# A change to a kernel

A Trainium2 kernel in raw Bass. Each change is traced through the code before it is run; then its result is given, and at the end why.

## The inputs

From the reference program:

~~~python
kernel_name = 'mk_prb_d2_jaxref_r8_7fa0b8'
~~~

The reference program's inputs, by name, type and shape:

~~~text
L0_attn_x: float32 [8, 512, 128]
L0_attn_Wk: float32 [128, 128]
L0_attn_Wq: float32 [128, 128]
L0_attn_Wv: float32 [128, 128]
L0_attn_Wo: float32 [128, 128]
L0_attn_bo: float32 [128]
L0_attn_kln_w: float32 [8]
L0_attn_kln_b: float32 [8]
L0_attn_qln_w: float32 [8]
L0_attn_qln_b: float32 [8]
L0_ffn_norm_gamma: float32 [128]
L0_ffn_slot_norm_gamma: float32 [128]
L0_ffn_slot_embeds: float32 [8, 64, 128]
L0_ffn_w1: float32 [8, 128, 512]
L0_ffn_b1: float32 [8, 512]
L0_ffn_w2: float32 [8, 512, 128]
L0_ffn_b2: float32 [8, 128]
L1_attn_w_q12: float32 [128, 256]
L1_attn_w_k12: float32 [128, 256]
L1_attn_w_v: float32 [128, 128]
L1_attn_lambda_q1: float32 [128]
L1_attn_lambda_k1: float32 [128]
L1_attn_lambda_q2: float32 [128]
L1_attn_lambda_k2: float32 [128]
L1_ffn_ln1_weight: float32 [128]
L1_ffn_ln1_bias: float32 [128]
L1_ffn_ln2_weight: float32 [128]
L1_ffn_ln2_bias: float32 [128]
L1_ffn_qkv_weight: float32 [256, 128]
L1_ffn_proj_weight: float32 [128, 128]
L1_ffn_router_weight: float32 [128, 8]
L1_ffn_moe_w1: float32 [8, 128, 512]
L1_ffn_moe_w2: float32 [8, 512, 128]
~~~

## The kernel

This version passes the check below. Parts that the changes do not touch are left out, as marked.

~~~python
from contextlib import ExitStack
import concourse.bass as bass
from concourse import mybir
ALU = mybir.AluOpType
ACT = mybir.ActivationFunctionType
F32 = mybir.dt.float32
F32R = mybir.dt.float32r
BF16 = mybir.dt.bfloat16
I32 = mybir.dt.int32
X = mybir.AxisListType.X
P = 128
B, T, D = 8, 512, 128
NT = T // P
TILES = B * NT
H, HD = 16, 8
ES, EXP, SLOTS = 512, 8, 64
HID = 512
NJ = HID // P
EPS = 1e-5
NEG = -1.0e30
BIG = 3.0e38
PT_AT = (0, T, 2 * T - P, 3 * T - 3 * P)
KV, S1 = 8, 8
NA = TILES // 2
A_TURN_BANKS = (0, 1, 6, 7)
RW = D + 1
CAP = 1280
class Chain:
    def __init__(self, eng, sem):
        self.eng, self.sem, self.start, self.n, self.it, self.per = eng, sem, 0, 0, 0, 0
    def loop(self, it, per):
        self.start, self.n, self.it, self.per = self.start + self.n, 0, it, per
    def end_loop(self, times):
        assert self.n == self.per, (self.n, self.per)
        self.start, self.n, self.it, self.per = self.start + times * self.per, 0, 0, 0
    def link(self, ins):
        self.n += 1
        ins.then_inc(self.sem, 1)
        self.eng.wait_ge(self.sem, self.it * self.per + (self.start + self.n))
def at(half, par, per, n):
    return half * (2 * per) + (par * per + n)
G = 4
NG = H // G
SL = 32
class Rounds:
    def __init__(self, times, ahead, period, length, streams):
        items, self.early, self.period = [], set(), period
        for time, item in times:
            if time < ahead:
                time += length
                self.early.add(item)
            items.append((time, item))
        self.order = [item for _, item in sorted(items)]
        self.streams = {name: [x for x in self.order if belongs(x)] for name, belongs in streams.items()}
    def passed(self, stream, it, ahead, kind, g, i):
        item = (kind, g % self.period, i)
        names = self.streams[stream]
        back = ahead + g // self.period - (item in self.early)
        return it * len(names) + ((2 + back) * len(names) + names.index(item) + 1)
    def place_before(self, stream, item, step, first):
        names = self.streams[stream]
        n = names.index(item)
        if first:
            earlier = [x for x in names[n % step:n:step] if x in self.early]
            return (earlier[-1], False) if earlier else (None, False)
        if n >= step:
            return names[n - step], False
        return names[-1 - (len(names) - 1 - n) % step], True
    def value(self, stream, it, item, earlier):
        names = self.streams[stream]
        return it * len(names) + ((1 if earlier else 2) * len(names) + names.index(item) + 1)
class Skip:
    def __init__(self, rounds, eng, sem, stream, times=1):
        self.eng, self.sem, self.names, self.times = eng, sem, rounds.streams[stream], times
        self.early = rounds.early
        self.past(-len(self.names))
    def past(self, given):
        n = given
        while n < len(self.names) and (n < 0 or self.names[n] not in self.early):
            n += 1
        if n > given:
            if given > 0:
                self.eng.wait_ge(self.sem, self.times * (len(self.names) + given))
            self.eng.sem_inc(self.sem, self.times * (n - given))
    def after(self, item):
        self.past(self.names.index(item) + 1)
AHEAD = 16.2
PG = 2 * NG
def item_times():
    for g in range(PG):
        for i in range(8):
            yield 8 * g + i, ("q", g, i)
            yield 8 * g + i + 12.3, ("k", g, i)
        for kt in range(NT):
            yield 8 * g + 2 * kt + 14.9, ("m", g, kt)
            yield 8 * g + 2 * kt + 16.3, ("pv", g, kt)
        yield 8 * g - 11.2, ("K", g, 0)
        yield 8 * g - 4.8, ("Q", g, 0)
        yield 8 * g + 9.6, ("Z", g, 0)
        yield 8 * g + 22.4 + 16.3 - 15.5, ("O", g, 0)
        if g % NG == NG - 1:
            yield 8 * g + 24.0, ("A", g, 0)
            yield 8 * g + 28.0, ("W", g, 0)
B_ROUNDS = Rounds(item_times(), AHEAD, PG, 8 * PG, {
    "q": lambda x: x[0] == "q", "k": lambda x: x[0] == "k", "unit": lambda x: x[0] in "qk",
    "m": lambda x: x[0] == "m", "pv": lambda x: x[0] == "pv", "ot": lambda x: x[0] == "pv" and x[2] == NT - 1,
    "rows": lambda x: x[0] == "q" and x[2] == 7, "misc": lambda x: x[0] in "KQZOAW",
    "K0": lambda x: x[0] == "K" and x[1] % NG == 0, "K1": lambda x: x[0] == "K" and x[1] % NG == 1,
    "K2": lambda x: x[0] == "K" and x[1] % NG == 2, "K3": lambda x: x[0] == "K" and x[1] % NG == 3})
EARLY = B_ROUNDS.early
def pair_of_banks(unit):
    return B_ROUNDS.streams["unit"].index(unit) % 3
def c_item_times():
    for b in range(2):
        t0 = 8 * b
        yield t0 - 4.0, ("g", b, 0)
        yield t0 - 2.3, ("x", b, 0)
        for u in range(8):
            yield t0 + u, ("l", b, u)
            if u >= 4:
                yield t0 + u + 1.8, ("c", b, u)
            yield t0 + u + (2.4 if u < 4 else 3.1), ("u", b, u)
        yield t0 + 11.4, ("s", b, 0)
C_ROUNDS = Rounds(c_item_times(), 3.45, 2, 16, {
    "g": lambda x: x[0] == "g", "turn": lambda x: x[0] in "xu", "l": lambda x: x[0] == "l",
    "c": lambda x: x[0] == "c", "s": lambda x: x[0] == "s",
    "ta": lambda x: x[0] == "x" or (x[0] == "u" and x[2] < 4), "td": lambda x: x[0] == "u" and x[2] >= 4})
C_TURN_BANKS = (0, 1, 7)
LAMBDA_INIT = 0.8
DSCALE = float(D) ** -0.25
def d_item_times():
    for b in range(2):
        t0 = 8 * b
        yield t0 - 8.4, ("y", b, 0)
        yield t0 - 7.4, ("Y", b, 0)
        for m in range(4):
            yield t0 - 6.4 + m, ("P", b, m)
        yield t0 - 2.4, ("V", b, 0)
        for u in range(8):
            yield t0 + u, ("s", b, u)
        for t in range(NT):
            yield t0 + 2 * t + 2.95, ("c", b, t)
            yield t0 + 2 * t + 3.9, ("T", b, t)
            yield t0 + 2 * t + 5.6, ("w", b, t)
            yield t0 + 4.20 + 0.3 * t, ("gp", b, t)
            yield t0 + 8.80 + 0.45 * t, ("gv", b, t)
        yield t0 + 5.27, ("gm", b, 0)
        yield t0 + 6.10, ("ge", b, 0)
        yield t0 + 7.60, ("gs", b, 0)
        yield t0 + 10.60, ("gf", b, 0)
        yield t0 + 11.90, ("o", b, 0)
D_ROUNDS = Rounds(d_item_times(), 4.1, 2, 16, {
    "y": lambda x: x[0] == "y", "misc": lambda x: x[0] in "YPV", "s": lambda x: x[0] == "s",
    "c": lambda x: x[0] == "c", "T": lambda x: x[0] == "T", "w": lambda x: x[0] == "w", "o": lambda x: x[0] == "o"})
def g_item_times():
    for e in range(2):
        for c, (turn, hidden, output) in enumerate(((-2.5, 0, 2), (-1.5, 1, 4), (-0.8, 3, 5))):
            yield 6 * e + turn, ("t", e, c)
            yield 6 * e + hidden, ("h", e, c)
            yield 6 * e + output, ("y", e, c)
G_ROUNDS = Rounds(g_item_times(), 0, 2, 12, {
    "t": lambda x: x[0] == "t", "h": lambda x: x[0] == "h", "y": lambda x: x[0] == "y"})
FQ = 4
SEEN = ((0, 3, 4, 7), (1, 2, 5, 6))
def build(nc, x_in, wqkv_in, wo_in, bo_in, qlnw_in, qlnb_in, klnw_in, klnb_in, gam_in, sgam_in, slots_in,
# ... lines 166 to 168 left out
    with ctx:
        def sb(name, shape, dt=F32, at=None):
            return (at or ctx).enter_context(nc.sbuf_tensor(name, shape, dt))
        def sem(name):
            return ctx.enter_context(nc.semaphore(name))
        pair01 = [ctx.enter_context(nc.psum_tensor(f"banks{i}", [P, 2, 512], F32)) for i in range(4)]
        bank = [pair01[i // 2][:, i % 2, :] for i in range(8)]
# ... lines 176 to 185 left out
        eps = sb("eps", [P, 1])
        turns = sem("turns")
        s_x = [sem(f"x_in{c}") for c in range(4)]
        s_w = sem("weights_in")
# ... lines 190 to 211 left out
        memB = ctx.enter_context(ExitStack())
        Bm = lambda name, shape, dt=F32: sb("B_" + name, shape, dt, at=memB)
        identb = Bm("identb", [P, P], BF16)
        mask_q, mask_k = Bm("mask_q", [P, P], BF16), Bm("mask_k", [P, P])
# ... lines 216 to 226 left out
        orc = Bm("orc", [P, NT, G])
        atok = Bm("atok", [P, NT, D])
        aT = Bm("aT", [P, T])
        B_in, B_const = sem("B_ln_in"), sem("B_constants")
        B_ks, B_qs, B_v, B_bo = sem("B_k_split"), sem("B_q_split"), sem("B_v_padded"), sem("B_bo_added")
        B_mf, B_me = sem("B_misc_full"), sem("B_misc_empty")
        B_kp = [sem(f"B_kp{i}") for i in range(NG)]
        B_s1, B_mx, B_m = sem("B_scores_q"), sem("B_max"), sem("B_max_in_q")
        B_s2, B_ex = sem("B_scores_k"), sem("B_exp")
        B_md, B_pv, B_ot = sem("B_masked"), sem("B_pv"), sem("B_o_in_sbuf")
        B_end = sem("B_over")
        memB.close()
        memC = ctx.enter_context(ExitStack())
        C = lambda name, shape, dt=F32: sb("C_" + name, shape, dt, at=memC)
        ec = C("ec", [P, 4, 512])
        xc = C("xc", [P, NT, D])
        gam, sgam = C("gam", [P, D]), C("sgam", [P, D])
        se, sn = C("se", [P, 4, D]), C("sn", [P, 4, D])
        sns = C("sns", [P, 4, 3])
        snT = C("snT", [P, ES])
        xf = C("xf", [P, TILES + 2 * NT])
        xfa = C("xfa", [P, 3, TILES])
        xg = C("xg", [P, 2, NT, D])
        xgT = C("xgT", [P, 2, T])
        nmax = C("nmax", [P, 4])
        esum, ersum = C("esum", [P, 4]), C("ersum", [P, 4])
        disp = C("disp", [P, NT, ES])
        comb = C("comb", [P, 2, 4, T])
        slotsT = C("slotsT", [P, B, ES])
        w1, w2 = C("w1", [P, 2, HID]), C("w2", [P, 2, NJ, D])
        b1, b2 = C("b1", [P, EXP * NJ]), C("b2", [P, EXP])
        hT = C("hT", [P, NJ, 512])
        pair = C("pair", [P, B, P])
        csum, crs = C("csum", [P, TILES + 2 * NT]), C("crs", [P, TILES])
        eo = C("eo", [P, B, 4, D])
        cst = C("cst", [P, 2, 4, T])
        C_in = sem("C_weights_in")
        C_ss, C_sd, C_snp, C_sns = sem("C_sn_sq"), sem("C_sn_sd"), sem("C_snT_psum"), sem("C_snT_sbuf")
        C_sn = sem("C_sn_ready")
        C_xf = sem("C_xf_sd")
        C_xg = sem("C_xg_ready")
        C_tp, C_ta, C_td = sem("C_turned_in_psum"), sem("C_turned_act"), sem("C_turned_dve")
        C_lg, C_mx, C_ex, C_sc = sem("C_logits"), sem("C_max"), sem("C_exp"), sem("C_scaled")
        C_sp, C_ss2 = sem("C_slots_psum"), sem("C_slots_sbuf")
        C_w = [sem("C_w_even"), sem("C_w_odd")]
        C_cw = [sem("C_comb_stored_even"), sem("C_comb_stored_odd")]
        C_hp, C_hs = sem("C_hidden_psum"), sem("C_hidden_sbuf")
        C_ep, C_es = sem("C_expert_psum"), sem("C_expert_sbuf")
        C_pp, C_ps = sem("C_pair_psum"), sem("C_pair_sbuf")
        C_st, C_op, C_os = [sem("C_staged_even"), sem("C_staged_odd")], sem("C_out_psum"), sem("C_out_sbuf")
        C_crs = sem("C_sums_inverted")
        memC.close()
        comb_dram = nc.dram_tensor("comb_dram", (B, P, 4 * T), F32, kind="Internal").ap()
        memQ.close()
        memD = ctx.enter_context(ExitStack())
        Dm = lambda name, shape, dt=F32, at=memD: sb("D_" + name, shape, dt, at=at)
        y = Dm("y", [P, TILES + 2 * NT, D])
        ao = Dm("ao", [P, TILES, D])
        lnc = Dm("lnc", [P, 4])
        wproj, wr = Dm("wproj", [P, D]), Dm("wr", [P, EXP])
        od = Dm("od", [P, TILES, D])
        drs = Dm("drs", [P, TILES + 2 * NT])
        memD1 = ctx.enter_context(ExitStack())
        D1 = lambda name, shape, dt=F32: Dm(name, shape, dt, memD1)
        q1 = D1("q1", [P, TILES, 2 * D])
        wqkv1, wqk, wv = D1("wqkv1", [P, 2 * D]), D1("wqk", [P, 4 * D]), D1("wv", [P, D])
# ... lines 293 to 325 left out
        memF = ctx.enter_context(ExitStack())
        Fm = lambda name, shape, dt=F32: sb("F_" + name, shape, dt, at=memF)
        ha = Fm("ha", [P, TILES, D])
        aos = Fm("aos", [P, 2, NT, D])
# ... lines 330 to 354 left out
        CT = CAP // P
        CHUNKS = ((0, 4), (4, 4), (8, 2))
# ... lines 357 to 372 left out
        rows_dram = nc.dram_tensor("rows_dram", (EXP * CAP, RW), F32, kind="Internal").ap()
        y_dram = nc.dram_tensor("y_dram", (2 * B * T, D), F32, kind="Internal").ap()
        block = ctx.enter_context(nc.Block())
        @block.sync
        def _(sp):
# ... lines 378 to 388 left out
            def expert_weights(pr, par):
                sp.dma_start(w1[:, par, :], w1_in[bass.ds(pr * (2 * P) + par * P, P), :]).then_inc(C_w[par], 16)
                sp.dma_start(w2[:, par, :, :], w2_in[bass.ds(pr * (2 * HID) + par * HID, HID), :].rearrange(
                    "(j p) d -> p j d", p=P)).then_inc(C_w[par], 16)
            expert_weights(0, 0)
            expert_weights(0, 1)
            with sp.Fori(0, B // 2) as hb:
                for par in range(2):
                    sp.wait_ge(C_ta, C_ROUNDS.passed("ta", hb, False, "u", par, 3))
                    sp.dma_start(comb_dram[bass.ds(hb * 2 + par, 1)].squeeze(0),
                                 comb[:, par, :, :].rearrange("p m n -> p (m n)")).then_inc(C_cw[par], 16)
# ... lines 400 to 412 left out
            def spread_keys(it, first):
                skips = [Skip(B_ROUNDS, sp, B_kp[g], f"K{g}", 64) for g in range(NG)] if first else None
                for item in B_ROUNDS.streams["misc"]:
                    kind, g, _ = item
                    if kind != "K" or (first and item not in EARLY):
                        continue
                    sp.wait_ge(B_me, B_ROUNDS.passed("misc", it, item in EARLY, kind, g, 0))
                    for r in range(G):
# ... lines 421 to 423 left out
                    if first:
                        skips[g % NG].after(item)
            spread_keys(-1, True)
            with sp.Fori(0, B // 2) as it:
# ... lines 428 to 449 left out
            def load_weights(pr, par):
                sp.dma_start(gw1[:, par, :], mw1_in[bass.ds(pr * (2 * P) + par * P, P), :]).then_inc(G_w[par], 16)
                sp.dma_start(gw2[:, par, :, :], mw2_in[bass.ds(pr * (2 * HID) + par * HID, HID), :].rearrange(
                    "(j p) d -> p j d", p=P)).then_inc(G_w[par], 16)
            def load_rows(pr, par):
                sp.dma_start(xe[:, par, :, :], rows_dram[bass.ds(pr * (2 * CAP) + par * CAP, CAP), :].rearrange(
                    "(p n) d -> p n d", p=P)).then_inc(G_x[par], 16)
# ... lines 457 to 468 left out
                    sp.wait_ge(G_tp, G_ROUNDS.passed("t", pr - 1, False, "t", par, 2))
                    sp.wait_ge(G_id, at(pr, par, 1, 0) - 1)
                    load_rows(pr, par)
                    sp.wait_ge(G_yp, G_ROUNDS.passed("y", pr - 1, False, "y", par, 2))
                    load_weights(pr, par)
                    sp.wait_ge(G_zs[par], pr * (16 * CT))
                    sp.sem_inc(G_zf, 1)
            sp.wait_ge(G_x[0], 16 * (EXP // 2))
            sp.sem_inc(G_x[0], 16)
            sp.wait_ge(G_w[0], 32 * (EXP // 2))
            sp.sem_inc(G_w[0], 32)
            with sp.Fori(0, B) as b:
                sp.wait_ge(G_xr, b + 1)
                sp.dma_start(out[bass.ds(b * T, T), :].rearrange("(i p) d -> p i d", p=P),
                             x[:, bass.ds(b * NT, NT), :]).then_inc(s_out, 16)
            sp.wait_ge(s_out, 16 * B)
        @block.gpsimd
        def _(pool):
            g = nc.gpsimd
            own = Chain(pool, pool_own)
            g.memset(eps[:], EPS).then_inc(s_const, 1)
            own.link(g.memset(ident[:], 0.0))
            g.affine_select(out=ident[:], in_=ident[:], compare_op=ALU.not_equal, fill=1.0, base=0,
                            pattern=[[-1, P]], channel_multiplier=1).then_inc(s_const, 1)
            pool.wait_ge(C_ps, 8 + 2)
            for par in range(2):
                pool.wait_ge(C_cw[par], 16 * (B // 2) + 16)
            own.link(g.tensor_copy(identb[:], ident[:]))
            own.link(g.memset(mask_q[:], 0.0))
            own.link(g.memset(mask_k[:], 1.0))
            own.link(g.affine_select(out=mask_q[:], in_=mask_q[:], compare_op=ALU.is_ge, fill=NEG, base=0,
                                     pattern=[[-1, P]], channel_multiplier=1))
            own.link(g.affine_select(out=mask_k[:], in_=mask_k[:], compare_op=ALU.is_ge, fill=0.0, base=0,
                                     pattern=[[1, P]], channel_multiplier=-1))
            g.memset(qs[:].bitcast(F32), 0.0)
            own.link(g.memset(ks[:].bitcast(F32), 0.0))
            own.link(g.memset(vp[:], 0.0))
            g.memset(ks[:].bitcast(F32).rearrange("p a t (h s) -> p (a t h) s", s=SL)[:, :, 3 * HD:3 * HD + 2], 1.0)
            own.link(g.memset(vp[:].rearrange("p a t (h s) -> p (a t h) s", s=SL)[:, :, HD:HD + 1], 1.0))
            g.memset(kp[:].bitcast(F32), 0.0).then_inc(B_const, 1)
            pool.wait_ge(B_in, 16 * 4)
            pool.wait_ge(A_done, 1)
            for n in range(2):
                own.link(g.tensor_scalar(lnw[:, n].rearrange("p (h c) -> p h c", c=HD), ln8[:, n:n + 1, :].broadcast_to([P, H, HD]),
                                         float(HD) ** -0.5 if n == 0 else 1.0, 0.0, ALU.mult, ALU.add))
                own.link(g.tensor_scalar(lnb[:, n].rearrange("p (h c) -> p h c", c=HD), ln8[:, 2 + n:3 + n, :].broadcast_to([P, H, HD]),
                                         float(HD) ** -0.5 if n == 0 else 1.0, 0.0, ALU.mult, ALU.add))
            pool.wait_ge(B_const, 1)
            with pool.Fori(0, B // 2) as hb:
                own.loop(hb, 2 * 8)
                for par in range(2):
                    i0 = hb * (2 * NT) + par * NT
                    g_last = NG * par + NG - 1 - PG
                    for n, padded, ready in ((1, ks, B_ks), (0, qs, B_qs)):
                        pool.wait_ge(B_mf, B_ROUNDS.passed("misc", hb, False, "KZ"[1 - n], g_last, 0))
                        pool.sem_inc(turns, 1)
                        src = qkv[:, bass.ds(i0, NT), n * D:(n + 1) * D].rearrange("p t (h c) -> p t h c", c=HD)
                        dst = padded[:, par].rearrange("p t (h s) -> p (t h) s", s=SL)
# ... lines 527 to 535 left out
                        if n == 0:
                            high = high.rearrange("p h (a c) -> p h a c", a=2)
                        pool.sem_inc(turns, 1)
                        own.link(g.tensor_copy(high, flat.unsqueeze(2).broadcast_to([P, NT * H, 2, HD])))
                        low = dst[:, :, 2 * HD:3 * HD] if n == 0 else dst[:, :, HD:2 * HD]
                        g.tensor_tensor(low, flat, dst[:, :, 0:HD].bitcast(F32), ALU.subtract).then_inc(ready, 1)
                        pool.wait_ge(ready, hb * 2 + (par + 1))
                    pool.wait_ge(B_pv, B_ROUNDS.passed("pv", hb, False, "pv", g_last, NT - 1))
                    pool.sem_inc(turns, 1)
                    for t in range(NT):
                        ins = g.tensor_copy(vp[:, par, t, :].rearrange("p (h s) -> p h s", s=SL)[:, :, 0:HD],
# ... lines 547 to 551 left out
                    g.tensor_tensor(xb, xb, bo[:].unsqueeze(1).broadcast_to([P, NT, D]), ALU.add).then_inc(B_bo, 1)
            own.end_loop(B // 2)
            for ready in (B_ks, B_qs, B_v):
                pool.wait_ge(ready, B)
# ... lines 556 to 570 left out
            with pool.Fori(0, NT) as j:
                for par in range(2):
                    def at4(n):
                        return at(j, par, 4, n)
# ... lines 575 to 586 left out
                    g.tensor_tensor(sc[:].rearrange("p n t h -> p n t h"), sc[:],
                                    smx[:].unsqueeze(2).broadcast_to([P, 4, S1, H]), ALU.subtract).then_inc(D_sub, 1)
                    pool.wait_ge(D_se, at(j, par, 1, 1))
                    off = 0
# ... lines 591 to 645 left out
        def _(dve):
# ... lines 647 to 665 left out
            with dve.Fori(0, TILES // NA) as it:
                for step in range(NA + 4):
                    n = it * NA + step
                    if step < NA:
                        dve.wait_ge(A_xTp, n + 1)
                        v.tensor_scalar(xnA[:, step % 4, :], x[:, bass.ds(n, 1), :].squeeze(1),
                                        st[:, bass.ds(n, 1), 0], rstd[:, bass.ds(n, 1)],
                                        ALU.subtract, ALU.mult).then_inc(A_xn, 1)
                    if 3 <= step < NA + 3:
                        dve.wait_ge(A_qp, n - 3 + 5)
# ... lines 676 to 705 left out
            def dve_round_c(it, first):
                skips = {"g": Skip(C_ROUNDS, dve, C_xg, "g"), "l": Skip(C_ROUNDS, dve, C_mx, "l"),
                         "c": Skip(C_ROUNDS, dve, C_sc, "c"), "u": Skip(C_ROUNDS, dve, C_td, "td")} if first else None
                for item in C_ROUNDS.order:
# ... lines 710 to 713 left out
                    def wait(sem_, stream, *what):
                        dve.wait_ge(sem_, C_ROUNDS.passed(stream, it, ahead, *what))
                    if kind == "g":
                        wait(C_sp, "s", "s", b - 2, 0)
# ... lines 718 to 725 left out
                    elif kind == "l":
                        wait(C_lg, "l", "l", b, u)
                        v.tensor_reduce(nmax[:, u % 4:u % 4 + 1], bank[2 + u % 4][:], X, ALU.max, negate=True
                                        ).then_inc(C_mx, 1)
# ... lines 730 to 752 left out
            with dve.Fori(0, EXP // 2) as pr:
                for par in range(2):
# ... lines 755 to 757 left out
                    v.tensor_scalar(pair[:, :, par * SLOTS:(par + 1) * SLOTS],
                                    bank[4 + par][:].rearrange("p (b s) -> p b s", b=B),
                                    b2[:, bass.ds(pr * 2 + par, 1)], None, ALU.add).then_inc(C_es, 1)
            dve.wait_ge(C_crs, 1)
            with dve.Fori(0, B // 2) as hb:
# ... lines 763 to 769 left out
            def dve_round(it, first):
                skips = {"q": Skip(B_ROUNDS, dve, B_mx, "q"), "m": Skip(B_ROUNDS, dve, B_md, "m"), "rows": Skip(B_ROUNDS, dve, B_m, "rows")} if first else None
                def max_q(item):
                    _, g, i = item
                    qt, hp = divmod(i, 2)
                    dve.wait_ge(B_s1, B_ROUNDS.passed("q", it, item in EARLY, "q", g, i))
                    v.tensor_reduce(mneg[:, g % 2, qt, 2 * hp:2 * hp + 2], banks2[pair_of_banks(item)][:, :, 0:(qt + 1) * P],
                                    X, ALU.max, negate=True).then_inc(B_mx, 1)
                def max_rows(item):
                    _, g, i = item
                    dve.wait_ge(B_mx, B_ROUNDS.passed("q", it, item in EARLY, "q", g, i))
                    rows = qs[:, g // NG, :, :].rearrange("p t (h s) -> p t h s", s=SL)[:, :, G * (g % NG):G * (g % NG) + G, :]
                    own.link(v.tensor_copy(rows[:, :, :, 3 * HD], mneg[:, g % 2, :, :]))
                    v.tensor_tensor(rows[:, :, :, 3 * HD + 1], mneg[:, g % 2, :, :],
                                    rows[:, :, :, 3 * HD].bitcast(F32), ALU.subtract).then_inc(B_m, 1)
                def masked(item):
                    _, g, kt = item
                    dve.wait_ge(B_ex, B_ROUNDS.passed("k", it, item in EARLY, "k", g, 2 * kt + 1))
                    w = pt[:, :, PT_AT[kt]:PT_AT[kt] + P]
                    v.scalar_tensor_tensor(out=w, in0=w, scalar=BIG, in1=mask_k[:].unsqueeze(1).broadcast_to([P, G, P]),
                                           op0=ALU.min, op1=ALU.mult).then_inc(B_md, 1)
                def normalise(g):
                    dve.wait_ge(B_mf, B_ROUNDS.passed("misc", it, False, "O", g, 0))
                    o = bank[6][:].rearrange("p (t h s) -> p t h s", t=NT, h=G)
                    own.link(v.reciprocal(orc[:], o[:, :, :, HD]))
                    if g % NG == 0:
                        dve.wait_ge(B_mf, B_ROUNDS.passed("misc", it, False, "A", g - 1, 0))
                    c0 = (g % NG) * G * HD
                    own.link(v.tensor_tensor(
                        atok[:, :, c0:c0 + G * HD].rearrange("p t (h c) -> p t h c", c=HD),
                        o[:, :, :, 0:HD], orc[:].unsqueeze(3).broadcast_to([P, NT, G, HD]), ALU.mult))
                    dve.sem_inc(B_me, 1)
# ... lines 802 to 874 left out
            def dve_round_d(it, first):
                skips = {"s": Skip(D_ROUNDS, dve, D_mx, "s"), "c": Skip(D_ROUNDS, dve, D_df, "c"),
                         "o": Skip(D_ROUNDS, dve, D_oe, "o")} if first else None
                for item in D_ROUNDS.order:
# ... lines 879 to 881 left out
                    def wait(sem_, stream, *what):
                        dve.wait_ge(sem_, D_ROUNDS.passed(stream, it, item in D_ROUNDS.early, *what))
                    i0 = (it + (item in D_ROUNDS.early)) * (2 * NT) + b * NT
                    if kind == "s":
# ... lines 886 to 942 left out
            own.end_loop(B // 2)
            v.tensor_scalar(oms[:], oms[:], 1.0 / D, None, ALU.mult).then_inc(D_sq, 1)
            dve.wait_ge(D_rms, 1)
            own.link(v.reciprocal(drs[:, 0:TILES], oms[:]))
# ... lines 947 to 987 left out
                    def wide(small):
                        return small.unsqueeze(2).broadcast_to([P, 2 * NT, EXP])
                    def best(src, top, one_hot):
                        own.link(v.tensor_reduce(top, src, X, ALU.max))
                        own.link(v.tensor_tensor(ra[:, h], src, wide(top), ALU.is_equal))
                        own.link(v.tensor_tensor(ra[:, h], ra[:, h], desc[:].unsqueeze(1).broadcast_to([P, 2 * NT, EXP]),
                                                 ALU.mult))
                        own.link(v.tensor_reduce(r3[:, h], ra[:, h], X, ALU.max))
                        own.link(v.tensor_tensor(one_hot, ra[:, h], wide(r3[:, h]), ALU.is_equal))
# ... lines 997 to 1023 left out
            own.end_loop(B // FQ)
            v.tensor_tensor(e2[:], top2[:], top1[:], ALU.subtract).then_inc(F_d, 1)
            own.link(v.tensor_scalar(kept[:], row[:], float(EXP * CAP), None, ALU.is_lt))
            dve.wait_ge(F_e, 1)
# ... lines 1028 to 1038 left out
            def dve_round_g(it, first):
                skips = {"t": Skip(G_ROUNDS, dve, G_ts, "t"), "y": Skip(G_ROUNDS, dve, G_ys, "y")} if first else None
                for item in G_ROUNDS.order:
# ... lines 1042 to 1046 left out
                    if kind == "t":
                        dve.wait_ge(G_tp, G_ROUNDS.passed("t", it, ahead, "t", e, c))
                        dve.wait_ge(G_hp, NJ * G_ROUNDS.passed("h", it, ahead, "h", e - 2, c))
                        xe_c = xeT[:, 0:n * P]
                        own.link(v.tensor_scalar(xe_c, bank[6 + (3 * e + c) % 2][:, 0:n * P], lnc[:, 2:3], lnc[:, 3:4],
                                                 ALU.mult, ALU.add))
                        if c == 0:
                            dve.wait_ge(G_w[e], it * 32 + 32 * (1 + ahead))
                            dve.wait_ge(G_hp, NJ * G_ROUNDS.passed("h", it, ahead, "h", e - 2, 2))
                            own.link(v.tensor_copy(w1h[:, e, :], gw1[:, e, :]))
                            own.link(v.tensor_tensor(w1l[:, e, :], gw1[:, e, :], w1h[:, e, :].bitcast(F32), ALU.subtract))
                        cols = slice(n0 * P, (n0 + n) * P)
                        own.link(v.tensor_copy(xh[:, e, cols], xe_c))
                        v.tensor_tensor(xl[:, e, cols], xe_c, xh[:, e, cols].bitcast(F32), ALU.subtract).then_inc(G_ts, 1)
                        dve.wait_ge(G_ts, G_ROUNDS.passed("t", it, ahead, "t", e, c))
                    else:
                        dve.wait_ge(G_yp, G_ROUNDS.passed("y", it, ahead, "y", e, c))
                        if c == 0:
                            dve.wait_ge(G_zf, it * 2 + (e + 1))
                        v.tensor_copy(yo[:, e, n0:n0 + n, :], bank[4 + (3 * e + c) % 2][:, 0:n * D].rearrange(
                            "p (n d) -> p n d", d=D)).then_inc(G_ys, 1)
                    if first:
                        skips[kind].after(item)
            dve_round_g(-1, True)
            with dve.Fori(0, EXP // 2) as it:
                own.loop(it, 2 * (2 * 3 + 2))
                dve_round_g(it, False)
            own.end_loop(EXP // 2)
            with dve.Fori(0, B // 2) as hb:
                own.loop(hb, 2 * 2)
                for par in range(2):
                    dve.wait_ge(G_bk[par], hb * 32 + 32)
# ... lines 1079 to 1086 left out
                    dve.sem_inc(G_xr, 1)
            own.end_loop(B // 2)
        @block.scalar
        def _(act):
# ... lines 1091 to 1108 left out
                                     ).then_inc(A_sq, 1)
            act.wait_ge(A_ss, TILES + 4)
            a.activation(rst8[:], rst8[:], ACT.Sqrt, bias=eps[:, 0:1], scale=1.0 / HD).then_inc(A_sd, 1)
            act.wait_ge(C_ss, 1)
            a.activation(sns[:, :, 1], sns[:, :, 0], ACT.Sqrt).then_inc(C_sd, 1)
            a.activation(xfa[:, 0, :], st[:, 0:TILES, 1], ACT.Sqrt, scale=float(D)).then_inc(C_xf, 1)
            act.wait_ge(C_snp, 1)
            a.copy(snT[:], bank[0][:]).then_inc(C_sns, 1)
            for par in range(2):
                act.sem_inc(C_cw[par], 16)
            def act_round_c(it, first):
                skips = {"l": Skip(C_ROUNDS, act, C_ex, "l"), "s": Skip(C_ROUNDS, act, C_ss2, "s"),
                         "ta": Skip(C_ROUNDS, act, C_ta, "ta")} if first else None
                for item in C_ROUNDS.order:
                    kind, b, u = item
                    ahead = item in C_ROUNDS.early
                    if kind in "gc" or (kind == "u" and u >= 4) or (first and not ahead):
                        continue
                    def wait(sem_, stream, *what):
                        act.wait_ge(sem_, C_ROUNDS.passed(stream, it, ahead, *what))
                    if kind in "xu":
                        wait(C_tp, "turn", kind, b, u)
                        src = bank[C_TURN_BANKS[C_ROUNDS.streams["turn"].index(item) % 3]][:]
                        if kind == "x":
                            a.copy(xgT[:, b, :], src).then_inc(C_ta, 1)
                        else:
                            if u == 0:
                                act.wait_ge(C_cw[b], it * 16 + 16 * (1 + ahead))
                            a.copy(comb[:, b, :, u * P:(u + 1) * P], src.rearrange("p (m n) -> p m n", m=4)
                                   ).then_inc(C_ta, 1)
                    elif kind == "l":
                        wait(C_mx, "l", "l", b, u)
                        wait(C_tp, "turn", "u", b - (u < 4), (u - 4) % 8)
                        acc = csum[:, bass.ds((it + ahead) * (2 * NT) + b * NT + u, 1)] if u < 4 else esum[:, u % 4:u % 4 + 1]
                        a.activation(ec[:, u % 4, :], bank[2 + u % 4][:], ACT.Exp, bias=nmax[:, u % 4:u % 4 + 1],
                                     accum_out=acc).then_inc(C_ex, 1)
                    else:
                        wait(C_sp, "s", "s", b, 0)
                        a.copy(slotsT[:, bass.ds(it * 2 + b, 1), :].squeeze(1), bank[6][:]).then_inc(C_ss2, 1)
                    if first:
                        skips["ta" if kind in "xu" else kind].after(item)
            act_round_c(-1, True)
            with act.Fori(0, B // 2) as it:
                act_round_c(it, False)
            act.sem_inc(C_ep, 1)
            with act.Fori(0, EXP // 2) as pr:
                for par in range(2):
                    act.wait_ge(C_ep, at(pr, par, 1, 1))
                    for j in range(NJ):
# ... lines 1158 to 1164 left out
            act.wait_ge(C_ps, 8 + 2)
            for n, w in enumerate((qlnw_in, klnw_in, qlnb_in, klnb_in)):
                act.dma_start(ln8[:, n, :], w.partition_broadcast(P)).then_inc(B_in, 16)
            def act_round(it, first):
                skips = {n: Skip(B_ROUNDS, act, s_, n) for n, s_ in (("k", B_ex), ("ot", B_ot), ("misc", B_me))} if first else None
                def turned(item, dst):
                    kind, g, _ = item
                    act.wait_ge(B_mf, B_ROUNDS.passed("misc", it, item in EARLY, kind, g, 0))
                    if kind == "K":
                        act.wait_ge(B_kp[(g - 2) % NG], 64 * B_ROUNDS.passed(f"K{(g - 2) % NG}", it, item in EARLY, "K", g - 2, 0))
                    a.copy(dst, bank[6][:]).then_inc(B_me, 1)
                def expo(item):
                    _, g, i = item
                    kt, hp = divmod(i, 2)
                    act.wait_ge(B_s2, B_ROUNDS.passed("k", it, item in EARLY, "k", g, i))
                    act.wait_ge(B_pv, B_ROUNDS.passed("pv", it, item in EARLY, "pv", g - 1, kt))
                    w = T - kt * P
                    a.activation(pt[:, 2 * hp:2 * hp + 2, PT_AT[kt]:PT_AT[kt] + w], banks2[pair_of_banks(item)][:, :, 0:w],
                                 ACT.Exp).then_inc(B_ex, 1)
                def out_T(item):
                    _, g, kt = item
                    act.wait_ge(B_pv, B_ROUNDS.passed("pv", it, item in EARLY, "pv", g, kt))
                    a.copy(ot[:, g % 2, :], bank[7][:]).then_inc(B_ot, 1)
                for item in B_ROUNDS.order:
                    kind, g, i = item
                    if first and item not in EARLY:
                        continue
                    if kind == "k":
                        expo(item)
                        if first:
                            skips["k"].after(item)
                    elif kind == "pv" and i == NT - 1:
                        out_T(item)
                        if first:
                            skips["ot"].after(item)
                    elif kind in ("K", "Q", "Z", "A"):
                        turned(item, {"K": kt_[:, g % 2, :], "Q": qt1[:, g % 2, :], "Z": qt2[:, g % 2, :], "A": aT[:]}[kind])
                        if first:
                            skips["misc"].after(item)
            act.wait_ge(C_os, TILES + 4)
            act_round(-1, True)
# ... lines 1206 to 1228 left out
            def act_round_d(it, first):
                skips = {"y": Skip(D_ROUNDS, act, D_ys, "y"), "misc": Skip(D_ROUNDS, act, D_me, "misc"),
                         "s": Skip(D_ROUNDS, act, D_ex, "s"), "T": Skip(D_ROUNDS, act, D_te, "T")} if first else None
                for item in D_ROUNDS.order:
# ... lines 1233 to 1235 left out
                    def wait(sem_, stream, *what):
                        act.wait_ge(sem_, D_ROUNDS.passed(stream, it, item in D_ROUNDS.early, *what))
                    stream = "misc" if kind in "YPV" else kind
                    if kind == "y":
# ... lines 1240 to 1242 left out
                    elif kind in "YPV":
                        wait(D_mf, "misc", kind, b, n)
                        dst = {"Y": yT[:, b, :], "P": qk[:, b, n, :], "V": vt[:, b].rearrange("p t d -> p (t d)")}[kind]
                        a.copy(dst, bank[6 + D_ROUNDS.streams["misc"].index(item) % 2][:]).then_inc(D_me, 1)
                    elif kind == "s":
                        wait(D_tf, "T", "T", b - 1, n // 2)
# ... lines 1249 to 1255 left out
                    elif kind == "ge":
                        act.wait_ge(D_sub, at(it, b, 1, 1))
                        a.activation(sc[:], sc[:], ACT.Exp, scale=float(HD) ** -0.5).then_inc(D_se, 1)
                    if first and stream in skips:
                        skips[stream].after(item)
            act.wait_ge(D_wq, 2)
            act_round_d(-1, True)
# ... lines 1263 to 1288 left out
            def act_round_g(it, first):
                if first:
                    Skip(G_ROUNDS, act, G_hs, "h", NJ)
                    return
                for item in G_ROUNDS.order:
                    kind, e, c = item
                    if kind != "h":
                        continue
                    n = CHUNKS[c][1] * P
                    act.wait_ge(G_yp, G_ROUNDS.passed("y", it, False, "y", (3 * e + c - 2) // 3, (c - 2) % 3))
# ... lines 1299 to 1314 left out
        def _(pe):
            t_ = nc.tensor
            pe.wait_ge(s_const, 2)
            pe.wait_ge(A_wc, 1)
            pe.sem_inc(A_xTs, 4)
            pe.sem_inc(A_qs, 4)
            pe.wait_ge(A_wc, 1)
            with pe.Fori(0, TILES // NA) as it:
                for step in range(NA + 2):
                    n = it * NA + step
                    if step < NA:
                        pe.wait_ge(A_xn, n + 1)
                        pe.wait_ge(A_xTs, n + 1)
                        t_.transpose(bank[A_TURN_BANKS[step % 4]][:, 0:P], xnA[:, step % 4, :], ident[:]).then_inc(A_xTp, 1)
                    if step >= 2:
                        pe.wait_ge(A_xTs, n - 2 + 5)
                        pe.wait_ge(A_qs, n - 2 + 1)
                        t_.matmul(bank[2 + (step - 2) % 4][:, 0:3 * D], xTA[:, (step - 2) % 4, :], wqkv[:], start=True,
                                  stop=True).then_inc(A_qp, 1)
            pe.wait_ge(C_sn, 1)
            pe.wait_ge(A_xTs, TILES + 4)
            for i in range(4):
                ins = t_.transpose(bank[0][:, i * P:(i + 1) * P], sn[:, i, :], ident[:])
            ins.then_inc(C_snp, 1)
            pe.wait_ge(C_sns, 1)
            def pe_round_c(it, first):
                skips = {"turn": Skip(C_ROUNDS, pe, C_tp, "turn"), "l": Skip(C_ROUNDS, pe, C_lg, "l"),
                         "s": Skip(C_ROUNDS, pe, C_sp, "s")} if first else None
                for item in C_ROUNDS.order:
                    kind, b, u = item
                    ahead = item in C_ROUNDS.early
                    if kind in "gc" or (first and not ahead):
                        continue
                    def wait(sem_, stream, *what):
                        pe.wait_ge(sem_, C_ROUNDS.passed(stream, it, ahead, *what))
                    if kind in "xu":
                        before, earlier = C_ROUNDS.place_before("turn", item, 3, first)
                        if before:
                            by_act = before in C_ROUNDS.streams["ta"]
                            pe.wait_ge(C_ta if by_act else C_td,
                                       C_ROUNDS.value("ta" if by_act else "td", it, before, earlier))
                        if kind == "x":
                            wait(C_xg, "g", "g", b, 0)
                            blocks = [xg[:, b, t, :] for t in range(NT)]
                        else:
                            if u < 4:
                                wait(C_ex, "l", "l", b, u)
                            else:
                                wait(C_sc, "c", "c", b, u)
                            blocks = [ec[:, u % 4, m * P:(m + 1) * P] for m in range(4)]
                        dst = bank[C_TURN_BANKS[C_ROUNDS.streams["turn"].index(item) % 3]]
                        for n, blk in enumerate(blocks):
                            ins = t_.transpose(dst[:, n * P:(n + 1) * P], blk, ident[:])
                        ins.then_inc(C_tp, 1)
                    elif kind == "l":
                        before, earlier = C_ROUNDS.place_before("l", item, 4, first)
                        if before:
                            pe.wait_ge(C_ex, C_ROUNDS.value("l", it, before, earlier))
                        if u == 0:
                            wait(C_ta, "ta", "x", b, 0)
                        k = (u % 4) * P
                        left, right = (xgT[:, b, k:k + P], snT[:]) if u < 4 else (snT[:, k:k + P], xgT[:, b, :])
                        t_.matmul(bank[2 + u % 4][:], left, right, start=True, stop=True).then_inc(C_lg, 1)
                    else:
                        wait(C_td, "td", "u", b, 7)
                        wait(C_ss2, "s", "s", b - 1, 0)
                        for t in range(NT):
                            ins = t_.matmul(bank[6][:], xg[:, b, t, :], disp[:, t, :], start=(t == 0), stop=(t == NT - 1))
                        ins.then_inc(C_sp, 1)
                    if first:
                        skips["turn" if kind in "xu" else kind].after(item)
            pe_round_c(-1, True)
            with pe.Fori(0, B // 2) as it:
                pe_round_c(it, False)
            pe.wait_ge(C_ss2, 2 * (B // 2 + 2))
            pe.wait_ge(C_ex, 16 * (B // 2 + 2))
            pe.wait_ge(C_ta, 10 * (B // 2 + 2))
            pe.sem_inc(C_hs, 4)
            pe.sem_inc(C_es, 2)
            pe.sem_inc(C_ps, 2)
            with pe.Fori(0, EXP // 2) as pr:
                for par in range(2):
                    e = pr * (2 * SLOTS) + par * SLOTS
                    pe.wait_ge(C_w[par], pr * 32 + 32)
                    for j in range(NJ):
                        pe.wait_ge(C_hs, at(pr, par, NJ, j + 1))
                        t_.matmul(bank[j][:], w1[:, par, j * P:(j + 1) * P], slotsT[:, :, bass.ds(e, SLOTS)],
# ... lines 1402 to 1409 left out
                for bb in range(B):
# ... lines 1411 to 1413 left out
                    if bb % 4 == 3:
                        ins.then_inc(C_pp, 1)
            skips = {n: Skip(B_ROUNDS, pe, s_, n) for n, s_ in (("q", B_s1), ("k", B_s2), ("pv", B_pv), ("misc", B_mf))}
            pe.wait_ge(C_ps, 8 + 2)
            pe.sem_inc(C_os, 4)
# ... lines 1419 to 1429 left out
                def batches(item):
                    return it * 2 + (2 * (item in EARLY) + item[1] // NG + 1)
                def free_banks(item):
                    before, earlier = B_ROUNDS.place_before("unit", item, 3, first)
                    if before:
                        pe.wait_ge(B_mx if before[0] == "q" else B_ex,
                                   B_ROUNDS.value(before[0], it, before, earlier))
                    return pair_of_banks(item)
# ... lines 1438 to 1451 left out
                def scores_k(item):
                    _, g, i = item
                    kt, hp = divmod(i, 2)
                    ring = free_banks(item)
                    if i == 0:
                        pe.wait_ge(B_me, B_ROUNDS.passed("misc", it, item in EARLY, "Z", g, 0))
                    for h in range(2):
                        dst = banks2[ring][:, h, 0:T - kt * P]
                        ins = t_.matmul(dst, kp[:, g % NG, 2 * hp + h, kt * P:(kt + 1) * P], qt2[:, g % 2, kt * P:T],
                                        start=True, stop=True)
                    ins.then_inc(B_s2, 1)
# ... lines 1463 to 1543 left out
            def pe_round_d(it, first):
                skips = {"misc": Skip(D_ROUNDS, pe, D_mf, "misc"), "s": Skip(D_ROUNDS, pe, D_sf, "s"),
                         "T": Skip(D_ROUNDS, pe, D_tf, "T"), "w": Skip(D_ROUNDS, pe, D_wf, "w")} if first else None
                for item in D_ROUNDS.order:
# ... lines 1548 to 1550 left out
                    def wait(sem_, stream, *what):
                        pe.wait_ge(sem_, D_ROUNDS.passed(stream, it, item in D_ROUNDS.early, *what))
                    stream = "misc" if kind in "YPV" else kind
                    if kind in "YPV":
# ... lines 1555 to 1644 left out
            def pe_round_g(it, first):
# ... lines 1646 to 1649 left out
                for item in G_ROUNDS.order:
# ... lines 1651 to 1656 left out
                    if kind == "t":
                        if c == 0:
                            pe.wait_ge(G_x[e], it * 16 + 16 * (1 + ahead))
                        before, earlier = G_ROUNDS.place_before("t", item, 2, first)
                        if before:
# ... lines 1662 to 1716 left out
def kernel(**inputs):
    import numpy as np
    import concourse.bacc as bacc
    from concourse.bass_utils import run_bass_kernel_spmd
    nc = bacc.Bacc("TRN2", target_bir_lowering=False, num_devices=1)
    arrays = {k: np.ascontiguousarray(v) for k, v in host_args(inputs).items()}
    args = {k: nc.dram_tensor(k, v.shape, mybir.dt.from_np(v.dtype), kind="ExternalInput").ap()
            for k, v in arrays.items()}
    out = nc.dram_tensor("out", (B * T, D), F32, kind="ExternalOutput").ap()
    build(nc, *args.values(), out)
    r = run_bass_kernel_spmd(nc, [arrays], core_ids=[0])
    return r.results[0]["out"].reshape(B, T, D)
~~~

## The check

Each version is built for the chip and then run in the instruction-level simulator with its race detector on. The run must end, and the outputs must be finite and agree with the reference within bounds. A version can fail by a data race, a semaphore race, a deadlock, NaN or inf, wrong values, a read of memory that it has not written, or a refusal by the build. The simulator fills memory that was never written with NaN and refuses most reads of bytes that still belong to an earlier tile. The race detector takes semaphore waits and drains, with what follows from them, as order. Queue order serves between TensorE's matmuls and transposes, except in the row-tile case below; on another engine it does not order a compute instruction's write after an earlier compute instruction's read, whatever the distance. It also counts as data races, when nothing orders them, two engines on one PSUM bank and 32-partition quadrant, reads included; two matmuls from different row tiles of one tiling mode into one bank and quadrant; and two Pool instructions in which different Q7 cores both read or both write the same 16 partitions, the cores being counted from each operand's start partition. A wait on an engine's compute instruction covers its earlier compute instructions. Most reads of SBUF or PSUM bytes last written under another tensor's name are refused, padding included.

## Change 1, to the kernel above

~~~diff
--- before.py
+++ after.py
@@ -110,11 +110,12 @@
 EARLY = B_ROUNDS.early
 def pair_of_banks(unit):
     return B_ROUNDS.streams["unit"].index(unit) % 3
+GX = (6.2, 4.6)
 def c_item_times():
     for b in range(2):
         t0 = 8 * b
-        yield t0 - 4.0, ("g", b, 0)
-        yield t0 - 2.3, ("x", b, 0)
+        yield t0 - GX[0], ("g", b, 0)
+        yield t0 - GX[1], ("x", b, 0)
         for u in range(8):
             yield t0 + u, ("l", b, u)
             if u >= 4:
@@ -123,7 +124,7 @@
         yield t0 + 11.4, ("s", b, 0)
 C_ROUNDS = Rounds(c_item_times(), 3.45, 2, 16, {
     "g": lambda x: x[0] == "g", "turn": lambda x: x[0] in "xu", "l": lambda x: x[0] == "l",
-    "c": lambda x: x[0] == "c", "s": lambda x: x[0] == "s",
+    "c": lambda x: x[0] == "c", "s": lambda x: x[0] == "s", "x": lambda x: x[0] == "x",
     "ta": lambda x: x[0] == "x" or (x[0] == "u" and x[2] < 4), "td": lambda x: x[0] == "u" and x[2] >= 4})
 C_TURN_BANKS = (0, 1, 7)
 LAMBDA_INIT = 0.8
@@ -248,6 +249,8 @@
         xfa = C("xfa", [P, 3, TILES])
         xg = C("xg", [P, 2, NT, D])
         xgT = C("xgT", [P, 2, T])
+        xgh, xgl = C("xgh", [P, 2, T], F32R), C("xgl", [P, 2, T], F32R)
+        snh, snl = C("snh", [P, ES], F32R), C("snl", [P, ES], F32R)
         nmax = C("nmax", [P, 4])
         esum, ersum = C("esum", [P, 4]), C("ersum", [P, 4])
         disp = C("disp", [P, NT, ES])
@@ -263,6 +266,7 @@
         C_in = sem("C_weights_in")
         C_ss, C_sd, C_snp, C_sns = sem("C_sn_sq"), sem("C_sn_sd"), sem("C_snT_psum"), sem("C_snT_sbuf")
         C_sn = sem("C_sn_ready")
+        C_snr, C_xr = sem("C_snT_parts"), sem("C_xgT_parts")
         C_xf = sem("C_xf_sd")
         C_xg = sem("C_xg_ready")
         C_tp, C_ta, C_td = sem("C_turned_in_psum"), sem("C_turned_act"), sem("C_turned_dve")
@@ -490,6 +494,27 @@
             own.link(g.memset(ident[:], 0.0))
             g.affine_select(out=ident[:], in_=ident[:], compare_op=ALU.not_equal, fill=1.0, base=0,
                             pattern=[[-1, P]], channel_multiplier=1).then_inc(s_const, 1)
+            pool.wait_ge(C_sns, 1)
+            own.link(g.tensor_copy(snh[:], snT[:]))
+            g.tensor_tensor(snl[:], snT[:], snh[:].bitcast(F32), ALU.subtract).then_inc(C_snr, 1)
+            def pool_round_c(it, first):
+                skips = {"x": Skip(C_ROUNDS, pool, C_xr, "x")} if first else None
+                for item in C_ROUNDS.streams["x"]:
+                    kind, b, u = item
+                    ahead = item in C_ROUNDS.early
+                    if first and not ahead:
+                        continue
+                    pool.wait_ge(C_ta, C_ROUNDS.passed("ta", it, ahead, "x", b, 0))
+                    pool.wait_ge(C_lg, C_ROUNDS.passed("l", it, ahead, "l", b - 2, 7))
+                    own.link(g.tensor_copy(xgh[:, b, :], xgT[:, b, :]))
+                    g.tensor_tensor(xgl[:, b, :], xgT[:, b, :], xgh[:, b, :].bitcast(F32), ALU.subtract).then_inc(C_xr, 1)
+                    if first:
+                        skips["x"].after(item)
+            pool_round_c(-1, True)
+            with pool.Fori(0, B // 2) as it:
+                own.loop(it, 2)
+                pool_round_c(it, False)
+            own.end_loop(B // 2)
             pool.wait_ge(C_ps, 8 + 2)
             for par in range(2):
                 pool.wait_ge(C_cw[par], 16 * (B // 2) + 16)
@@ -1130,6 +1155,7 @@
                         wait(C_tp, "turn", kind, b, u)
                         src = bank[C_TURN_BANKS[C_ROUNDS.streams["turn"].index(item) % 3]][:]
                         if kind == "x":
+                            wait(C_xr, "x", "x", b - 2, 0)
                             a.copy(xgT[:, b, :], src).then_inc(C_ta, 1)
                         else:
                             if u == 0:
@@ -1336,7 +1362,7 @@
             for i in range(4):
                 ins = t_.transpose(bank[0][:, i * P:(i + 1) * P], sn[:, i, :], ident[:])
             ins.then_inc(C_snp, 1)
-            pe.wait_ge(C_sns, 1)
+            pe.wait_ge(C_snr, 1)
             def pe_round_c(it, first):
                 skips = {"turn": Skip(C_ROUNDS, pe, C_tp, "turn"), "l": Skip(C_ROUNDS, pe, C_lg, "l"),
                          "s": Skip(C_ROUNDS, pe, C_sp, "s")} if first else None
@@ -1371,10 +1397,12 @@
                         if before:
                             pe.wait_ge(C_ex, C_ROUNDS.value("l", it, before, earlier))
                         if u == 0:
-                            wait(C_ta, "ta", "x", b, 0)
+                            wait(C_xr, "x", "x", b, 0)
                         k = (u % 4) * P
-                        left, right = (xgT[:, b, k:k + P], snT[:]) if u < 4 else (snT[:, k:k + P], xgT[:, b, :])
-                        t_.matmul(bank[2 + u % 4][:], left, right, start=True, stop=True).then_inc(C_lg, 1)
+                        for i, (x_, s_) in enumerate(((xgh, snh), (xgh, snl), (xgl, snh))):
+                            left, right = (x_[:, b, k:k + P], s_[:]) if u < 4 else (s_[:, k:k + P], x_[:, b, :])
+                            ins = t_.matmul(bank[2 + u % 4][:], left, right, start=(i == 0), stop=(i == 2))
+                        ins.then_inc(C_lg, 1)
                     else:
                         wait(C_td, "td", "u", b, 7)
                         wait(C_ss2, "s", "s", b - 1, 0)
~~~

### Trace

**Step 1. The hunks, without judgement.**
- `GX = (6.2, 4.6)`: moves the round-C items `g` from `t0 - 4.0` to `t0 - 6.2` and `x` from `t0 - 2.3` to `t0 - 4.6`.
- `C_ROUNDS` gains a stream `"x"`.
- New SBUF tensors: `xgh`, `xgl` `[P, 2, T]` and `snh`, `snl` `[P, ES]`, all F32R.
- New semaphores `C_snr`, `C_xr`.
- Pool: splits `snT`, then runs `pool_round_c`, which splits `xgT` per batch before the existing `pool.wait_ge(C_ps, 8 + 2)`.
- ACT: an extra wait on `C_xr` before writing `xgT`.
- PE: `C_sns` becomes `C_snr`, the logits wait becomes `C_xr`, and one fp32 matmul becomes three F32R matmuls into bank `2 + u % 4`.

**Step 2. The new order, by hand.** `Rounds(c_item_times(), 3.45, 2, 16, ...)`: a time below 3.45 gains 16 and the item becomes early.
- `g0`: -6.2, early, 9.8. `x0`: -4.6, early, 11.4.
- `g1`: 1.8, early, 17.8. `x1`: 3.4, early, 19.4. Before the change `g1` (4.0) and `x1` (5.7) were not early.
- `l(0,0..3)`: 16 to 19, early. `u(0,0)`: 18.4 and `u(0,1)`: 19.4, early.
- Not early: `u(0,2)` 4.4, `u(0,3)` 5.4, `l(0,4..7)` 4 to 7, `c(0,4..7)` 5.8 to 8.8, `u(0,4..7)` 7.1, 8.1, 9.1, 10.1, `s0` 11.4, `s1` 19.4, and the rest of batch 1.

Ties such as `u(0,1)` with `x1` are resolved once in the sorted list, so every engine has the same order. What matters is that `g0` at 9.8 now falls before `u(0,7)` at 10.1 and before `s0` at 11.4. With the old offset it stood at 12.0, after both.

**Step 3. Do the small new operands hold up?** `snT` is written by ACT in `a.copy(snT[:], bank[0][:]).then_inc(C_sns, 1)`, and Pool waits `C_sns` 1 before reading it. `snh` is linked through `own.link` before `snl` reads it. `C_snr` covers both for the PE. Pool touches only SBUF, as it must. F32R destinations of Pool copies and subtractions already appear in the attention split, and F32R matmuls have the same operand shapes there. The three matmuls form one accumulation group in one bank: `start` on the first, `stop` on the third, N = 512, one full bank. These lines are legal.

Space: 8 KiB plus 4 KiB per partition is added. The allocations around C are partly left out, so no total can be formed.

**Step 4. Does the prologue (`first`, it = -1) get through?**
- `C_sp` through PE's Skip: the `s` stream is `s0, s1`, neither early. `past(-2)` runs n from -2 to 2 and adds 4. `C_sp` = 4.
- DVE `g0`: `passed("s", -1, 1, "s", -2, 0)`: back = 1 - 1 - 0 = 0, value -2 + (2·2 + 0 + 1) = 3. Met by 4.
- DVE `g1`: b - 2 = -1, kind index 1, back 0, value -2 + 6 = 4. Met.
- `C_xr`: both `x` items early, so `past(-2)` stops at n = 0 and adds 2. ACT's wait for `x0`: back = 1 - 1 - 1 = -1, value -2 + (2 + 0 + 1) = 1; for `x1`: 2. Both met.
- Pool's `C_lg` wait: the `l` stream is `l04..l07, l10..l17, l00..l03`. PE's Skip adds 16 + 12 = 28. For `x0`, `l(-2,7)`: -16 + 32 + 3 + 1 = 20, met. For `x1`, `l(-1,7)`: -16 + 32 + 11 + 1 = 28, met.
- PE's `l(0,0)` waits `C_xr` for `x0`: -2 + (2·2 + 1) = 3, one real increment, given by Pool.

The prologue closes. It issues `g0, x0, l00, l01, g1, l02, u00, l03` and the tied pair.

**Step 5. The first loop trip (it = 0) on DVE.** Which DVE items precede `g0`? In order: `l04`, `l05`, `c04`, `l06`, `c05`, `l07`, `u04` (7.1), `c06`, `l10`, `u05` (8.1), `c07` (8.8), `l11`, `u06` (9.1), then `g0` (9.8), then `l12` (10), then `u07` (10.1).

That `u >= 4` belongs to DVE shows in `"u": Skip(C_ROUNDS, dve, C_td, "td")`, and ACT skips it with `kind == "u" and u >= 4`.

DVE at `g0` runs the printed `wait(C_sp, "s", "s", b - 2, 0)`. With ahead true: back = 1 + (-2 // 2) - 0 = 0, so the value is 0·2 + (2·2 + 0 + 1) = 5. `C_sp` stands at 4 from the Skip, so the wait needs the first real `s0`, that of batch 0. This is sensible: `xg[:, 0]` is still the left operand of `s0`.

**Step 6. Can PE issue that `s0` meanwhile?** PE's branch for `s` begins `wait(C_td, "td", "u", b, 7)`. Stream `td` has 8 items: `u04..u07, u14..u17`, none early. DVE's Skip gives 16. The value is `passed("td", 0, False, "u", 0, 7)` = 0 + (2·8 + 3 + 1) = 20. So four real `td` increments are needed: `u04`, `u05`, `u06`, `u07`. At `g0` DVE has given three, so `C_td` is at most 19. The fourth is `u07`, behind the blocked wait on the same DVE stream.

Question: could another stream add to `C_td` or `C_sp`? `C_td` is raised by DVE's `u` items and its Skip; `C_sp` by `ins.then_inc(C_sp, 1)` after the `s` matmuls and by PE's Skip. In the prologue no `s` or `td` item is early, so `after` never runs for them. The Skip totals 4 and 16 are therefore final.

Could DVE pass a blocked wait? Each engine has its own instruction stream and program counter, and DVE is strict FIFO. `u07` is later in program order, so it is never issued.

**Step 7. The left-out lines.** Lines 710 to 713, 718 to 725 and 730 to 743 of `dve_round_c` are unseen. The loop runs over `C_ROUNDS.order`, the wait on `s` for `b - 2` is printed as the first act of `g`, and neither line is in the diff. With the old times `g0` came at 12.0, after `u07`, so DVE reached the wait with `C_td` at 20 and `s0` could go ahead.

**Step 8. Remaining places.** `g1` at 17.8 waits for `s1` at 19.4, value 6, and `s1` needs `u17` at 18.1, again behind `g1` on DVE. The same cycle would hold for batch 1. Pool's `own.loop(it, 2)` against two links per round (two `x` items, one link each) gives `n == per`, so `end_loop`'s assertion holds. ACT's `C_xr` wait orders the `xgT` rewrite after Pool's read, and Pool's `C_lg` wait orders the `xgh`/`xgl` rewrite after PE's reads. No race shows there.

**Step 9. Weighing.** The cycle DVE `g0` → PE `s0` → DVE `u07` is independent of timing and closes in the first loop trip, after a clean prologue. The added operands look legal and ordered. The forecast is a run that stops with DVE waiting for `C_sp` ≥ 5 and PE for `C_td` ≥ 20.

Verdict before the run: it deadlocks (chance of passing: 3 in 100).

### Result

The version deadlocked.

~~~text
DeadlockException: Deadlock detected!
simulate(): machine quiescent with 5 timeline(s) still parked — deadlock:
  Core 0: DVE waits for PE, PE waits for DVE.
  The program has branches, so an instruction said to be still to come may never run.
  Core 0: DVE is stuck at I-9971 (FusedRegOps, just before kernel.py:745): C_slots_psum (Sem162) is 4 and must be >= 5. PE I-7228 (Matmult, kernel.py:1410) would add 1, but comes 4 instructions after I-7224, where PE is stuck; 1 more instruction would add to it.
  Core 0: PE is stuck at I-7224 (EventSemaphore, just before kernel.py:1410): C_turned_dve (Sem157) is 19 and must be >= 20. DVE I-2038 (TensorCopy, kernel.py:764) adds 1 on each pass of its loop, and DVE is stuck in that loop at I-9971; 7 more instructions would add to it.
  Core 0: ACT is stuck at I-5419 (RegisterAlu, just before kernel.py:1169): C_max (Sem159) is 38 and must be >= 39. DVE I-2001 (TensorReduce, kernel.py:753) adds 1 on each pass of its loop, and DVE is stuck in that loop at I-9971; 15 more instructions would add to it.
  Core 0: PL is stuck at I-9863 (FusedRegOps, just before kernel.py:509): C_turned_act (Sem156) is 22 and must be >= 25. ACT I-5365 (TensorCopy, kernel.py:1163) adds 1 on each pass of its loop, and ACT is stuck in that loop at I-5419; 9 more instructions would add to it.
  Core 0: SP is stuck at I-9841 (FusedRegOps, just before kernel.py:402): C_turned_act (Sem156) is 22 and must be >= 27. ACT I-5365 (TensorCopy, kernel.py:1163) adds 1 on each pass of its loop, and ACT is stuck in that loop at I-5419; 9 more instructions would add to it.
~~~

## Trying a fix

Steps 5 and 6 found it: DVE at g0 has C_slots_psum 4 and needs 5; PE at s0 has C_turned_dve 19 and needs 20. GX[0] = 6.2 is at fault. A repair must keep both g items behind their s items, with x following g.

~~~diff
--- before.py
+++ after.py
@@ -111,5 +111,5 @@
 def pair_of_banks(unit):
     return B_ROUNDS.streams["unit"].index(unit) % 3
-GX = (6.2, 4.6)
+GX = (4.4, 2.9)
 def c_item_times():
     for b in range(2):
~~~

Now g0 stands at 11.6, behind u07 (10.1) and s0 (11.4); g1 at 3.6 follows the previous trip's s1, and is no longer early. The x items stand at 13.1 and 5.1, clear of ties. C_xr gets 3 from its Skip, and l00 needs 4, which Pool's first split gives. The turn banks shift by one place for the x and u3 items, but place_before follows the order. The main risk is a race or value fault that the deadlock hid. Chance of passing: 85 in 100.

The patched version passed the check.

The run confirms that the new order closes and that the check finds no other fault in the patched version (not run on a chip). The patch cures it and gives up most of the earlier `g` and `x` times, their margin over 4.0 and 2.3 now being 0.4 and 0.6. "must keep both g items behind their s items" is too strong: `g0` has to follow `u07`, and `x0` to follow `s0`. By the code a `GX[0]` below 5.9 would do that for `g0`. The shift of the turn banks for only the `x` and `u3` items holds against the kernel before change 1; against change 1 most turn items shift.

## Why change 1 failed

The rule comes from the code: a wait must not need an increment that its own engine issues later. What protected these lines before the change was the old time of `g`, which listed it after the last `u` turn of the batch whose `xg` half it rewrites. The Trainium skill gives each engine its own instruction stream, so a chip would hang too.

The trace in hindsight. Steps 5 and 6 decided it. The result settles step 7's doubt: the left-out lines of `dve_round_c` do not break the cycle, since DVE is parked on that wait. Step 3's legality of the F32R operands is borne out by the patched version, which keeps those lines, and the build accepted the space that step 3 left open. Step 8's second cycle, `g1` before `u17`, was not reached; the patched version lacks it: `g1` at 3.6 is not below 3.45, so it waits for the previous trip's `s1`, value 4 in the first trip. Step 8's closings on races were not tested by the failing run: the first rewrite of `xgT` in the loop would raise `C_ta` to 25, and it stood at 22. The patched version keeps both waits and ran to its end with no race reported.

To carry over. When an item in a software-pipelined schedule is moved earlier, list what its wait needs on the other engine, and check that no increment in that chain now comes later in the moved item's own engine stream.
